# A change to a kernel

A Trainium2 kernel in raw Bass. Each change is traced through the code before it is run; then its result is given, and at the end why.

## The inputs

From the reference program:

~~~python
kernel_name = 'mk_adaln_d1_jaxref_r8_79fd5a'
_drawn_inputs = setup_inputs
def setup_inputs(seed: int=0):
    np.random.seed(seed)
    _w = jnp.asarray
    def _L0_attn_setup():
        import jax, jax.numpy as jnp
        import numpy as np
        B, S, E = (2, 256, 128)
        H, W_SIZE = (16, 128)
        D = E // H
        key = jax.random.key(seed)
        ks = jax.random.split(key, 7)
        std = 1.0 / np.sqrt(E)
        return {'x': jax.random.normal(ks[0], (B, S, E), dtype=jnp.float32), 'Wq': jax.random.normal(ks[1], (E, E), dtype=jnp.float32) * std, 'bq': jax.random.normal(ks[2], (E,), dtype=jnp.float32) * std, 'Wk': jax.random.normal(ks[3], (E, E), dtype=jnp.float32) * std, 'bk': jax.random.normal(ks[4], (E,), dtype=jnp.float32) * std, 'Wv': jax.random.normal(ks[5], (E, E), dtype=jnp.float32) * std, 'bv': jax.random.normal(ks[6], (E,), dtype=jnp.float32) * std}
    _L0_attn_in = _L0_attn_setup()
    def _L0_ffn_setup():
        import jax, jax.numpy as jnp
        import numpy as np
        D_MODEL = 128
        N_EXPERTS = 8
        TOP_K = 2
        FFN_HIDDEN = 4 * D_MODEL
        key = jax.random.key(seed)
        ks = jax.random.split(key, 6)
        def xavier(k, shape):
            fan_in, fan_out = (shape[-2], shape[-1])
            lim = jnp.sqrt(6.0 / (fan_in + fan_out))
            return jax.random.uniform(k, shape, jnp.float32, -lim, lim)
        x = jax.random.normal(ks[0], (4, 256, D_MODEL), jnp.float32)
        w_gate = xavier(ks[1], (N_EXPERTS, D_MODEL))
        W1 = xavier(ks[2], (N_EXPERTS, D_MODEL, FFN_HIDDEN))
        b1 = jnp.zeros((N_EXPERTS, FFN_HIDDEN), jnp.float32)
        W2 = xavier(ks[3], (N_EXPERTS, FFN_HIDDEN, D_MODEL))
        b2 = jnp.zeros((N_EXPERTS, D_MODEL), jnp.float32)
        return {'x': x, 'w_gate': w_gate, 'W1': W1, 'b1': b1, 'W2': W2, 'b2': b2}
    _L0_ffn_in = _L0_ffn_setup()
    _L0_c = _w((lambda *s: np.random.randn(*s).astype(np.float32) * 0.05)(32, 128))
    _L0_wmod = _w((lambda *s: np.random.randn(*s).astype(np.float32) * 0.05)(128, 6 * 128) * 128 ** (-0.5))
    _d = {'L0_attn_x': _L0_attn_in['x'], 'L0_attn_Wq': _L0_attn_in['Wq'], 'L0_attn_bq': _L0_attn_in['bq'], 'L0_attn_Wk': _L0_attn_in['Wk'], 'L0_attn_bk': _L0_attn_in['bk'], 'L0_attn_Wv': _L0_attn_in['Wv'], 'L0_attn_bv': _L0_attn_in['bv'], 'L0_ffn_w_gate': _L0_ffn_in['w_gate'], 'L0_ffn_W1': _L0_ffn_in['W1'], 'L0_ffn_b1': _L0_ffn_in['b1'], 'L0_ffn_W2': _L0_ffn_in['W2'], 'L0_ffn_b2': _L0_ffn_in['b2'], 'L0_c': _L0_c, 'L0_wmod': _L0_wmod}
    _x0 = _d['L0_attn_x']
    _d['L0_attn_x'] = jax.random.normal(jax.random.fold_in(jax.random.key(seed), 1), (32, 256, 128), dtype=_x0.dtype)
    del _x0
    return _d
def setup_inputs(seed=0):
    import zlib
    import numpy as np
    out = dict(_drawn_inputs(seed))
    spreads = {'L0_ffn_b1': (0.0, 0.764), 'L0_ffn_b2': (0.0, 0.611)}
    factors = {'L0_attn_bq': 8.0, 'L0_attn_bk': 8.0, 'L0_attn_bv': 8.0}
    for name, (base, spread) in spreads.items():
        noise = np.random.default_rng([zlib.crc32(name.encode()), seed]).standard_normal(out[name].shape)
        drawn = base * np.exp(spread * noise) if base else spread * noise
        out[name] = jnp.asarray(drawn.astype(out[name].dtype))
    for name, factor in factors.items():
        out[name] = (out[name] * factor).astype(out[name].dtype)
    return out
~~~

## The kernel

This version passes the check below. Parts that the changes do not touch are left out, as marked.

~~~python
from contextlib import ExitStack
import concourse.bass as bass
from concourse import mybir
P = 128
F32 = mybir.dt.float32
F32R = mybir.dt.float32r
BF16 = mybir.dt.bfloat16
I32 = mybir.dt.int32
ALU = mybir.AluOpType
ACT = mybir.ActivationFunctionType
AX_X = mybir.AxisListType.X
NB, S, E = 32, 256, 128
H, D = 16, 8
TOK = NB * S
WINDOW = 128
NBLK = S // WINDOW
HG = 4
GB = H // HG
CB = 2
CG = CB * GB
CT = CB * S
NT = CT // P
CHUNKS = NB // CB
GROUPS = CHUNKS * CG
R = S // H
C = S // R
CQ = C // 4
BODY = 2 * CG
BODIES = GROUPS // BODY
LAG = 16
SLOT = 32
SHIFT = 3 * D
NV = D + 1
EPS = 1e-5
MASKED = -1.0e30
U32 = mybir.dt.uint32
NE, TOPK = 8, 2
HID = 512
HC = HID // P
EXP = 2 * HID + HC + E
ROW = E + 2
TR = 256
REGION = TOK + TR
STEPS = -(-(TOPK * TOK + NE * (TR - 1)) // (4 * TR)) * 4
SU = 4
TAB_STEPS = 18
DVE_BIAS, DVE_SILU, DVE_WEIGHTS, DVE_MOD = 9, 21, 31, 51
def after(eng, sem, count):
    if not isinstance(count, int) or count > 0:
        eng.wait_ge(sem, count)
def live(i, n):
    return not isinstance(i, int) or 0 <= i < n
def over_groups(eng, slot):
    for g in range(BODY):
        slot(0, g)
    with eng.Fori(1, BODIES - 1) as it:
        for g in range(BODY):
            slot(it, g)
    for g in range(BODY):
        slot(BODIES - 1, g)
    for g in range(LAG):
        slot(BODIES, g)
NEWTON = 3
RSTD_STEPS = 3 + 3 * NEWTON
def rsqrt_guess(dve, sem, done, out, var, half):
    dve.tensor_scalar(half, var, EPS, None, ALU.add).then_inc(sem, 1)
    dve.wait_ge(sem, done + 1)
    dve.tensor_scalar(out.bitcast(I32), half.bitcast(I32), 1, None, ALU.logical_shift_right).then_inc(sem, 1)
    dve.wait_ge(sem, done + 2)
    dve.tensor_scalar(out.bitcast(I32), out.bitcast(I32), -1.0, float(0x5F3759DF - 2 ** 31), ALU.mult, ALU.add).then_inc(sem, 1)
def rsqrt_newton(dve, sem, done, k, out, half, tmp):
    done = done + 3 + 3 * k
    dve.wait_ge(sem, done)
    dve.tensor_tensor(tmp, out, out, ALU.mult).then_inc(sem, 1)
    dve.wait_ge(sem, done + 1)
    dve.scalar_tensor_tensor(out=tmp, in0=tmp, scalar=0.5, in1=half, op0=ALU.mult, op1=ALU.mult).then_inc(sem, 1)
    dve.wait_ge(sem, done + 2)
    dve.scalar_tensor_tensor(out=out, in0=tmp, scalar=-1.5, in1=out, op0=ALU.add, op1=ALU.mult).then_inc(sem, 1)
def over_steps(eng, step):
    bodies = STEPS // SU
    for u in range(SU):
        step(0, u)
    with eng.Fori(1, bodies - 1) as it:
        for u in range(SU):
            step(it, u)
    for u in range(SU):
        step(bodies - 1, u)
    step(bodies, 0)
def build(nc, x, wq, bq, wk, bk, wv, bv, w_gate, w1, b1, w2, b2, cond, wmod, out):
    with ExitStack() as ctx:
        def sb(name, shape, dt=F32):
            return ctx.enter_context(nc.sbuf_tensor(name, shape, dt))
        def passing(scope, name, shape, dt=F32):
            return scope.enter_context(nc.sbuf_tensor(name, shape, dt))
        def psum(name):
            return ctx.enter_context(nc.psum_tensor(name, [P, 512], F32))
        def sem(name):
            return ctx.enter_context(nc.semaphore(name))
        def dram(name, shape):
            return nc.dram_tensor(name, shape, F32, kind="Internal").ap()
# ... lines 101 to 109 left out
        pB = psum("pB")
        ident = sb("ident", [P, P])
# ... lines 112 to 144 left out
        nshift = sb("nshift", [P, 4, GB, HG, NBLK], F32R)
        nshiftT = sb("nshiftT", [HG * NBLK, 2, P], F32R)
# ... lines 147 to 260 left out
        s_nm = sem("s_nm")
        s_tm = sem("s_tm")
        s_tmcp = sem("s_tmcp")
        s_m = [sem("s_m0"), sem("s_m1")]
# ... lines 265 to 270 left out
        s_tocp = sem("s_tocp")
        s_mk = sem("s_mk")
        s_mkcp = sem("s_mkcp")
# ... lines 274 to 333 left out
        NLD = 8
        def hid_bank(r, c):
            bank = (pS1, pS2)[r][c // 2]
            return bank[:, (c % 2) * TR:(c % 2 + 1) * TR]
        def apart(eng, sem, count):
            if not isinstance(count, int):
                count = eng.to_reg(count)
                eng.wait_ge(s_ld, 16 * NLD)
            after(eng, sem, count)
# ... lines 343 to 346 left out
        def rows_of(ap, i, n=1):
            return ap[bass.ds(i, n)]
        @block.sync
        def _(sp):
# ... lines 351 to 358 left out
            def load_x_at(t, par):
                apart(sp, s_xn, NT * (t - 1))
                sp.dma_start(x_in[:, par, :, :].rearrange("p (b k) e -> p b k e", b=CB),
                             rows_of(x_tok, CB * t, CB).rearrange("b p k e -> p b k e")).then_inc(s_x[par], 16)
# ... lines 363 to 380 left out
            def store_v(u):
                apart(sp, s_v, u + 1)
                sp.dma_start(rows_of(v_rows, u).rearrange("o (a p) e -> p (o a) e", p=P),
                             v_tok[:, :, :]).then_inc(s_vst, 16)
            def load_v(u, par):
                apart(sp, s_pv, CG * (u - 1))
                apart(sp, s_mk, CB * (u - 1))
                apart(sp, s_vst, 16 * (u + 1))
                heads = rows_of(v_rows, u).rearrange("o t e -> (o t e)").rearrange(
                    "(h k p d) -> k p h d", k=NBLK, p=P, d=D)
                for k in range(NBLK):
                    sp.dma_start(v_slot[:, par, k, :, :, 0:D].rearrange("p g h d -> p (g h) d"),
                                 heads[k]).then_inc(s_vr, 16)
            def spread_q(u, par):
                apart(sp, s_q, CQ * (u + 1))
                apart(sp, s_s2, CG * HG * (u - 1))
                for h in range(HG):
                    rows = slice(SLOT * h, SLOT * h + SLOT)
                    sp.dma_start(q_diag[rows, par, :, h, :].bitcast(F32),
                                 q_pack[rows, :, :].bitcast(F32)).then_inc(s_qb, 16)
# ... lines 401 to 404 left out
            def slot(it, g):
                G, T, s = BODY * it + g, 2 * it + g // CG, g % CG
                par = (g // CG) % 2
                if s == 2 and live(T + 2, CHUNKS):
                    load_x_at(T + 2, par)
                if live(G - 1, GROUPS):
                    apart(sp, s_tmcp, G)
                    gp = (g - 1) % BODY
                    for h in range(HG):
                        row = SLOT * h + SHIFT
                        sp.dma_start(
                            q_diag[row:row + 1, gp // CG, gp % CG, h, :].bitcast(F32).rearrange("o (k i) -> o k i", k=NBLK),
                            nshiftT[NBLK * h:NBLK * h + NBLK, (g - 1) % 2, :].bitcast(F32)).then_inc(s_m[(g - 1) % 2], 16)
                if s == 1 and live(T + 1, CHUNKS) and live(T, CHUNKS):
                    store_v(T + 1)
                if s == 4 and live(T + 1, CHUNKS) and live(T, CHUNKS):
                    load_v(T + 1, 1 - par)
                if s == 5 and live(T + 1, CHUNKS) and live(T, CHUNKS):
                    spread_q(T + 1, 1 - par)
                if g % GB == 2 and live(GB * it + g // GB - 2, NB):
                    B = GB * it + g // GB - 2
                    apart(sp, s_h2, B)
                    sp.dma_start(cs_all[:, :, :], rows_of(mod_rows, B)[:, 3:5, :].broadcast_to([P, 2, E])).then_inc(s_cs, 16)
                if g % GB == 1:
                    B = GB * it + g // GB
# ... lines 430 to 439 left out
            def B_par(g):
                return (g // GB) % 2
# ... lines 442 to 447 left out
            def tile_load(it, u):
                st = SU * it + u
                if not live(st, STEPS):
                    return
                row = sp.value_load(table[0:1, 0, bass.ds(st, 1)], min_val=0, max_val=NE * REGION - TR)
                apart(sp, s_yout, NBLK * (st - SU + 1))
                sp.dma_start(xs[:, u, :, :],
                             x_expert[bass.ds(row, TR)].rearrange("(a p) w -> p a w", p=P)).then_inc(s_xs[u], 16)
            over_steps(sp, tile_load)
            sp.wait_ge(s_ysc, 16 * NBLK * STEPS)
            def last_load(t, r, n):
                apart(sp, s_fs[r], 16 * n)
                for k in range(TOPK):
                    sp.dma_start(fin_y[:, r, k, :, :],
                                 y_token[k * TOK:(k + 1) * TOK].rearrange("(t a p) e -> t p a e", a=NT, p=P)[
                                     bass.ds(t, 1)].rearrange("t p a e -> p (t a) e")).then_inc(s_fl[r], 16)
                sp.dma_start(fin_x[:, r, :, :].rearrange("p (b k) e -> p b k e", b=CB),
                             rows_of(x_mid_tok, CB * t, CB).rearrange("b p k e -> p b k e")).then_inc(s_fl[r], 16)
                sp.dma_start(fin_gb[:, r, :, :], rows_of(mod_rows, CB * t, CB)[:, 5, :].rearrange(
                    "(o b) e -> o b e", o=1).broadcast_to([P, CB, E])).then_inc(s_fl[r], 16)
            def last_store(t, r):
                apart(sp, s_fc, t + 1)
                sp.dma_start(rows_of(out_tok, CB * t, CB).rearrange("b p k e -> p b k e"),
                             fin_x[:, r, :, :].rearrange("p (b k) e -> p b k e", b=CB)).then_inc(s_fs[r], 16)
            last_load(0, 0, 0)
            with sp.Fori(0, CHUNKS // 2 - 1) as it:
                last_load(2 * it + 1, 1, it)
                last_store(2 * it, 0)
                last_load(2 * it + 2, 0, it + 1)
                last_store(2 * it + 1, 1)
            last_load(CHUNKS - 1, 1, CHUNKS // 2 - 1)
            last_store(CHUNKS - 2, 0)
            last_store(CHUNKS - 1, 1)
            for r in range(2):
                sp.wait_ge(s_fs[r], 16 * CHUNKS // 2)
        @block.gpsimd
        def _(pool):
            pool.memset(c_in[:, :], 0.0).then_inc(s_pool0, 1)
            pool.memset(bias_lhs[:, :, :, :], 0.0).then_inc(s_pool0, 1)
            pool.memset(q_diag[:, :, :, :, :].bitcast(F32).rearrange("p a g h i -> p (a g h i)"), 0.0).then_inc(s_pool0, 1)
            pool.memset(ident[:, :], 0.0).then_inc(s_pool0, 1)
            pool.memset(tri[:, :, :], 1.0).then_inc(s_pool0, 1)
            pool.memset(neg[:, :, :], 0.0).then_inc(s_pool0, 1)
            pool.memset(nfloor[:, :], 0.0).then_inc(s_pool0, 1)
            pool.memset(v_slot[:, :, :, :, :, :].rearrange("p a k g h d -> p (a k g h d)"), 0.0).then_inc(s_pool0, 1)
            pool.iota(row_id[:, :], pattern=[[0, 1]], base=0, channel_multiplier=1).then_inc(s_pool0, 1)
            pool.wait_ge(s_pool0, 9)
            pool.memset(v_slot[:, :, :, :, :, D:D + 1].rearrange("p a k g h d -> p (a k g h) d"), 1.0).then_inc(s_pool0, 1)
            pool.affine_select(out=ident[:, :], in_=ident[:, :], compare_op=ALU.not_equal, fill=1.0, base=0,
                               pattern=[[-1, P]], channel_multiplier=1).then_inc(s_pool0, 1)
            pool.affine_select(out=tri[:, 0, :], in_=tri[:, 0, :], compare_op=ALU.is_ge, fill=0.0, base=0,
                               pattern=[[-1, P]], channel_multiplier=1).then_inc(s_pool0, 1)
            pool.affine_select(out=tri[:, 1, :], in_=tri[:, 1, :], compare_op=ALU.is_ge, fill=0.0, base=-1,
                               pattern=[[1, P]], channel_multiplier=-1).then_inc(s_pool0, 1)
# ... lines 502 to 507 left out
            pool.wait_ge(s_pool0, 16)
            pool.tensor_copy(identb[:, :], ident[:, :]).then_inc(s_pool0, 1)
            pool.tensor_copy(before_b[:, :], tri[:, 1, :]).then_inc(s_pool0, 1)
            pool.memset(ones_b[:, :], 1.0).then_inc(s_pool0, 1)
# ... lines 512 to 525 left out
            def slot(it, g):
                G, T, s = BODY * it + g, 2 * it + g // CG, g % CG
                par = (g // CG) % 2
                if live(G - 2, GROUPS):
# ... lines 530 to 546 left out
                if g % GB == 3 and live(GB * it + g // GB - 1, NB):
                    B = GB * it + g // GB - 1
                    b = (g // GB - 1) % 2
                    apart(pool, s_mkcp, B + 1)
                    apart(pool, s_e, B + 1)
                    for k in range(NBLK):
# ... lines 553 to 555 left out
                    apart(pool, s_f1, NBLK * (B + 1))
                    apart(pool, s_tocp, GB * (B + 1))
                    rows = o_rows[:, b, :, :, :].rearrange("p k h v -> p (k h v)")
                    pool.tensor_tensor(rows, rows, o_tmp[:, :, :, :].rearrange("p k h v -> p (k h v)"),
                                       ALU.add).then_inc(s_f2, 1)
                if g % GB == 0 and live(GB * it + g // GB - 2, NB):
                    B = GB * it + g // GB - 2
# ... lines 563 to 596 left out
            def scatter_y(it, u):
                st = SU * it + u - 1
                if not live(st, STEPS):
                    return
                apart(pool, s_yout, NBLK * (st + 1))
                apart(pool, s_dest, st + 1)
                apart(pool, s_ysc, 16 * NBLK * st)
                for k in range(NBLK):
                    pool.indirect_dma_start(y_token[:, :], bass.IndirectOffsetOnAxis(ap=dest[:, (u - 1) % SU, k:k + 1], axis=0),
                                            y_out[:, (u - 1) % 2, k, :], None).then_inc(s_ysc, 16)
            over_steps(pool, scatter_y)
            def last_gate(t, r):
                apart(pool, s_fa, t + 1)
                y = fin_y[:, r, 0, :, :].rearrange("p (b k) e -> p b k e", b=CB)
                pool.tensor_tensor(y, y, fin_gb[:, r, :, :].unsqueeze(2).broadcast_to([P, CB, NBLK, E]),
                                   ALU.mult).then_inc(s_fb, 1)
            with pool.Fori(0, CHUNKS // 2) as it:
                last_gate(2 * it, 0)
                last_gate(2 * it + 1, 1)
        @block.vector
        def _(dve):
            dve0 = [0]
            def step(ins):
                dve0[0] += 1
                ins.then_inc(s_dve0, 1)
                dve.wait_ge(s_dve0, dve0[0])
# ... lines 623 to 657 left out
            for n in range(2):
                view = pP[0][:, n * P:(n + 1) * P].rearrange("p (c d) -> p c d", d=D)
                scale = float(D) ** -0.5 if n == 0 else 1.0
                step(dve.memset(w_slot[:, n, :, SHIFT:SLOT], 0.0))
                for part in range(3):
# ... lines 663 to 685 left out
            def layer_stats(t, par, n):
                dve.wait_ge(s_x[par], 16 * (n + 1))
                after(dve, s_aggr, NT * t)
                for a in range(NT):
                    dve.bn_stats(stats[:, a, :], x_in[:, par, a, :]).then_inc(s_stats, 1)
            def layer_mean(t):
                apart(dve, s_stats, NT * (t + 1))
                apart(dve, s_off, t)
                for a in range(NT):
                    dve.bn_aggr(mean_var[:, a, :], stats[:, a, :]).then_inc(s_aggr, 1)
            def layer_guess(t):
                dve.wait_ge(s_aggr, NT * (t + 1))
                after(dve, s_xn, NT * t)
                rsqrt_guess(dve, s_rstd, RSTD_STEPS * t, rstd[:, :], mean_var[:, :, 1], half_var[:, :])
            def layer_newton(t, k):
                rsqrt_newton(dve, s_rstd, RSTD_STEPS * t, k, rstd[:, :], half_var[:, :], r_tmp[:, :])
            def layer_offset(t):
                dve.wait_ge(s_rstd, RSTD_STEPS * (t + 1))
                dve.scalar_tensor_tensor(out=mean_off[:, :], in0=mean_var[:, :, 0], scalar=-1.0, in1=rstd[:, :],
                                         op0=ALU.mult, op1=ALU.mult).then_inc(s_off, 1)
            def layer_terms(t, par, n):
                layer_stats(t, par, n)
                layer_mean(t)
                layer_guess(t)
                for k in range(NEWTON):
                    layer_newton(t, k)
                layer_offset(t)
            def values(u):
                dve.wait_ge(s_pB, (CQ + 1) * u + 1)
                after(dve, s_vst, 16 * u)
                dve.tensor_tensor(v_tok[:, :, :], pP[1][:, :].rearrange("p (a e) -> p a e", a=NT),
                                  bv_all[:, :].unsqueeze(1).broadcast_to([P, NT, E]), ALU.add).then_inc(s_v, 1)
            def pack(u, n, i, par):
# ... lines 719 to 729 left out
                dve.scalar_tensor_tensor(out=dst, in0=rounded[:, n, :, :].bitcast(F32), scalar=low_mask[:, n:n + 1],
                                         in1=pP[n][:, :].rearrange("p (c n) -> p c n", c=4),
                                         op0=ALU.mult, op1=ALU.add).then_inc(s_q if n == 0 else s_k, 1)
            def batch_stats(B, b):
                dve.wait_ge(s_fin, B + 1)
                after(dve, s_aggr2, NBLK * B)
                for k in range(NBLK):
                    dve.bn_stats(stats2[:, k, :], x_new[:, b, k, :]).then_inc(s_stats2, 1)
            def batch_mean(B):
                apart(dve, s_stats2, NBLK * (B + 1))
                apart(dve, s_off2, B)
                for k in range(NBLK):
                    dve.bn_aggr(mean_var2[:, k, :], stats2[:, k, :]).then_inc(s_aggr2, 1)
            def batch_guess(B):
                dve.wait_ge(s_aggr2, NBLK * (B + 1))
                after(dve, s_n2, NBLK * B)
                rsqrt_guess(dve, s_rstd2, RSTD_STEPS * B, rstd2[:, :], mean_var2[:, :, 1], half_var2[:, :])
            def batch_newton(B, k):
                rsqrt_newton(dve, s_rstd2, RSTD_STEPS * B, k, rstd2[:, :], half_var2[:, :], r_tmp2[:, :])
            def batch_offset(B):
                dve.wait_ge(s_rstd2, RSTD_STEPS * (B + 1))
                dve.scalar_tensor_tensor(out=mean_off2[:, :], in0=mean_var2[:, :, 0], scalar=-1.0, in1=rstd2[:, :],
                                         op0=ALU.mult, op1=ALU.mult).then_inc(s_off2, 1)
            def take_logits(B):
                dve.wait_ge(s_lg, B + 1)
                dve.tensor_copy(logits[:, :, :].rearrange("p k x -> p (k x)"), pO[:, S:S + NBLK * NE]).then_inc(s_lgc, 1)
            def largest(B):
                apart(dve, s_lgc, B + 1)
                for k in range(NBLK):
                    dve.max(top[:, k, :], logits[:, k, :]).then_inc(s_mx, 1)
            def largest_at(B):
                apart(dve, s_mx, NBLK * (B + 1))
                for k in range(NBLK):
                    dve.max_index(top_at[:, k, :], top[:, k, :], logits[:, k, :]).then_inc(s_ix, 1)
                after(dve, s_eg, B)
                dve.tensor_tensor(top_arg[:, :, :], top[:, :, :], top[:, :, 0:1].broadcast_to([P, NBLK, NE]),
                                  ALU.subtract).then_inc(s_ein, 1)
                dve.wait_ge(s_ix, NBLK * (B + 1))
                dve.tensor_copy(top_atf[:, :, :], top_at[:, :, 0:TOPK]).then_inc(s_ixf, 1)
            def mark_chosen(B):
                dve.wait_ge(s_ixf, B + 1)
                for k in range(NBLK):
                    dve.tensor_tensor(chosen[:, k, :, :], expert_id[:, :].unsqueeze(1).broadcast_to([P, TOPK, NE]),
                                      top_atf[:, k, :].unsqueeze(2).broadcast_to([P, TOPK, NE]), ALU.is_equal).then_inc(s_oh, 1)
                dve.wait_ge(s_oh, NBLK * (B + 1))
                dve.tensor_tensor(chosen_b[:, :, :], chosen[:, :, 0, :], chosen[:, :, 1, :], ALU.add).then_inc(s_ch, 1)
            def places(B):
                dve.wait_ge(s_pre, B + 1)
                dve.tensor_tensor(place[:, :, :], pO[:, S:S + NBLK * NE].rearrange("p (k x) -> p k x", k=NBLK),
                                  next_row[:, :].unsqueeze(1).broadcast_to([P, NBLK, NE]), ALU.add).then_inc(s_pos, 1)
                dve.wait_ge(s_pos, 2 * B + 1)
                dve.tensor_tensor(next_row[:, :], pO[:, S + NBLK * NE:S + (NBLK + 1) * NE], next_row[:, :],
                                  ALU.add).then_inc(s_pos, 1)
            def chosen_places(B):
                for k in range(NBLK):
                    dve.tensor_tensor(place_of[:, k, :, :], chosen[:, k, :, :],
                                      place[:, k, :].unsqueeze(1).broadcast_to([P, TOPK, NE]), ALU.mult).then_inc(s_prod, 1)
            def rows_f(B):
                dve.wait_ge(s_prod, NBLK * (B + 1))
                dve.tensor_reduce(row_f[:, :, :].rearrange("p k e -> p (k e)"),
                                  place_of[:, :, :, :].rearrange("p k e x -> p (k e) x"), AX_X, ALU.add).then_inc(s_rowf, 1)
            def rows_i(B, b):
                dve.wait_ge(s_rowf, B + 1)
                dve.tensor_copy(row_i[:, b, :, :], row_f[:, :, :]).then_inc(s_row, 1)
            def gate_sums(B):
                dve.wait_ge(s_eg, B + 1)
                dve.tensor_reduce(gate_sum[:, :], top_exp[:, :, :], AX_X, ALU.add).then_inc(s_gsum, 1)
            def gate_inverse(B):
                dve.wait_ge(s_gsum, B + 1)
                dve.reciprocal(gate_inv[:, :], gate_sum[:, :]).then_inc(s_ginv, 1)
            def gates(B, b):
                dve.wait_ge(s_ginv, B + 1)
                dve.tensor_tensor(h2_rows[:, b, :, :, E + 1].rearrange("p e k -> p k e"), top_exp[:, :, 0:TOPK],
                                  gate_inv[:, :].unsqueeze(2).broadcast_to([P, NBLK, TOPK]), ALU.mult).then_inc(s_gate, 1)
# ... lines 804 to 810 left out
            def slot(it, g):
# ... lines 812 to 814 left out
                def maxima(h):
                    dve.wait_ge(s_s1, HG * G + h + 1)
                    dve.tensor_reduce(row_max[:, g % 2, h, :], pS1[h % 2][:, :].rearrange("p (k j) -> p k j", k=NBLK),
                                      AX_X, ALU.max).then_inc(s_red, 1)
# ... lines 819 to 830 left out
                if j == 3 and live(B - 2, NB):
                    batch_newton(B - 2, 1)
                if s == 5 and live(T + 2, CHUNKS):
                    layer_mean(T + 2)
                if s == 6 and live(T + 2, CHUNKS):
                    layer_offset(T + 2)
                if live(G, GROUPS):
# ... lines 838 to 840 left out
                if j == 0 and live(B - 1, NB):
                    dve.wait_ge(s_nm, GB * B)
                    after(dve, s_f1, NBLK * (B - 2))
                    dve.tensor_scalar(e_arg[:, (g // GB - 1) % 2, :],
                                      nshift[:, (g // GB - 1) % 4, :, :, :].bitcast(F32).rearrange("p g h k -> p (g h k)"),
                                      0.0, None, ALU.min).then_inc(s_earg, 1)
                if j == 2 and live(B - 3, NB):
                    largest_at(B - 3)
# ... lines 849 to 851 left out
                if j == 3 and live(B - 2, NB):
                    batch_newton(B - 2, 2)
                if s == 5 and live(T + 2, CHUNKS):
                    layer_guess(T + 2)
                if live(G, GROUPS):
# ... lines 857 to 866 left out
                if j == 1 and live(B - 2, NB):
                    batch_stats(B - 2, b)
                if s == 5 and live(T + 2, CHUNKS):
                    layer_newton(T + 2, 0)
                if j == 0 and live(B - 2, NB):
# ... lines 872 to 874 left out
                if live(G, GROUPS):
                    maxima(3)
                    dve.wait_ge(s_red, HG * G + HG)
                    dve.scalar_tensor_tensor(out=nshift[:, (g // GB) % 4, g % GB, :, :], in0=row_max[:, g % 2, :, :],
                                             scalar=-1.0, in1=nfloor[:, :].unsqueeze(1).broadcast_to([P, HG, NBLK]),
                                             op0=ALU.mult, op1=ALU.min).then_inc(s_nm, 1)
                if prep and 1 <= s <= CQ:
                    pack(T + 1, 0, s - 1, 1 - par)
# ... lines 883 to 886 left out
                if j == 2 and live(B - 2, NB):
                    batch_newton(B - 2, 0)
                if s == 4 and live(T + 2, CHUNKS):
                    layer_stats(T + 2, par, it + 1)
                if s == 5 and live(T + 2, CHUNKS):
                    layer_newton(T + 2, 1)
                    layer_newton(T + 2, 2)
# ... lines 894 to 900 left out
            def entry(ins):
                tab[0] += 1
                ins.then_inc(s_tab, 1)
                dve.wait_ge(s_tab, tab[0])
# ... lines 905 to 920 left out
            entry(dve.tensor_scalar(step_lim[:, :], step_lim[:, :], last_tile[:, 0:1], None, ALU.add))
            entry(dve.tensor_tensor(step_row[:, :], step_row[:, :], step_lim[:, :], ALU.min))
            entry(dve.tensor_scalar(step_row[:, :], step_row[:, :], float(TR), None, ALU.mult))
            entry(dve.scalar_tensor_tensor(out=step_row[:, :], in0=step_expert[:, :], scalar=float(REGION),
# ... lines 925 to 931 left out
            def weights(st, r):
                e = dve.value_load(table[0:1, 1, bass.ds(st, 1)], min_val=0, max_val=NE - 1)
                after(dve, s_y, st - SU + 1)
                after(dve, s_ysum, st - SU + 1)
                dve.tensor_copy(w_ring[:, r, :], experts[:, bass.ds(e, 1), :].rearrange("p o n -> p (o n)")).then_inc(s_w, 1)
            def turned(st, r, x):
                dve.wait_ge(s_xt, st + 1)
                dve.tensor_copy(xsT[:, r, :], pB[:, 0:TR]).then_inc(s_xtc, 1)
                after(dve, s_ysc, 16 * NBLK * (st - SU + 1))
                dve.tensor_copy(dest[:, x, :], xs[:, x, :, E]).then_inc(s_dest, 1)
            weights(0, 0)
            turned(0, 0, 0)
            def expert_step(it, u):
                st = SU * it + u
                if live(st + 1, STEPS):
                    weights(st + 1, (u + 1) % SU)
                    turned(st + 1, (u + 1) % 2, (u + 1) % SU)
                if live(st - 1, STEPS):
                    r = (u - 1) % 2
                    dve.wait_ge(s_y, st)
                    after(dve, s_yout, NBLK * (st - 2))
                    dve.tensor_tensor(y_sum[:, r, :, :], pO[:, 0:NBLK * E].rearrange("p (k e) -> p k e", k=NBLK),
                                      w_ring[:, (u - 1) % SU, 2 * HID + HC:EXP].unsqueeze(1).broadcast_to([P, NBLK, E]),
                                      ALU.add).then_inc(s_ysum, 1)
            over_steps(dve, expert_step)
            def last_sum(t, r, n):
                dve.wait_ge(s_fl[r], 64 * (n + 1))
                dve.tensor_tensor(fin_y[:, r, 0, :, :], fin_y[:, r, 0, :, :], fin_y[:, r, 1, :, :], ALU.add).then_inc(s_fa, 1)
            def last_add(t, r):
                dve.wait_ge(s_fb, t + 1)
                dve.tensor_tensor(fin_x[:, r, :, :], fin_x[:, r, :, :], fin_y[:, r, 0, :, :], ALU.add).then_inc(s_fc, 1)
            with dve.Fori(0, CHUNKS // 2) as it:
                for r in range(2):
                    last_sum(2 * it + r, r, it)
                    last_add(2 * it + r, r)
        @block.scalar
        def _(act):
            act.wait_ge(s_ld, 16 * NLD)
            act.activation(c_exp[:, :], c_in[:, :], ACT.Exp, scale=-1.0).then_inc(s_act0, 1)
            def modulate(u):
                act.wait_ge(s_pA, (CQ + 1) * u + 1)
                after(act, s_pB, (CQ + 1) * u)
                for b in range(CB):
                    act.activation(hT[:, b * S:(b + 1) * S], pP[0][:, b * S:(b + 1) * S], ACT.Identity,
                                   scale=scaleT[:, 0, bass.ds(CB * u + b, 1)],
                                   bias=shiftT[:, 0, bass.ds(CB * u + b, 1)]).then_inc(s_hT, 1)
            def round_piece(u, n, i):
                act.wait_ge(s_pB if n else s_pA, (CQ + 1) * u + 2 + i)
                act.activation(rounded[:, n, :, :].rearrange("p c n -> p (c n)"), pP[n][:, :],
                               ACT.Copy).then_inc(s_rk if n else s_rq, 1)
            def normalise(t, par):
                act.wait_ge(s_off, t + 1)
                after(act, s_pA, (CQ + 1) * (t - 1) + 1)
                for a in range(NT):
                    act.activation(xn[:, a, :], x_in[:, par, a, :], ACT.Identity, scale=rstd[:, a:a + 1],
                                   bias=mean_off[:, a:a + 1]).then_inc(s_xn, 1)
            normalise(0, 0)
            act.wait_ge(s_dve0, DVE_MOD)
            modulate(0)
            for i in range(CQ):
                round_piece(0, 0, i)
                round_piece(0, 1, i)
            normalise(1, 1)
            def slot(it, g):
                G, T, s = BODY * it + g, 2 * it + g // CG, g % CG
                par = (g // CG) % 2
                B, j = GB * it + g // GB, g % GB
                b = (g // GB) % 2
                prep = live(T + 1, CHUNKS) and live(T, CHUNKS)
                batch = GB * it + (g - 4) // GB
                b4 = ((g - 4) // GB) % 2
                def exponentials(h):
                    act.wait_ge(s_s2, HG * (G - 2) + h + 1)
                    if h == 0:
                        after(act, s_pv, G - 3)
                    act.activation(probs[:, g % 2, h, :], pS2[h % 2][:, :], ACT.Exp).then_inc(s_exp, 1)
                if live(G - 4, GROUPS):
                    act.wait_ge(s_to, G - 3)
                    if g % GB == 0:
                        after(act, s_fin, batch - 1)
                    act.copy(o_rows[:, b4, :, HG * (g % GB):HG * (g % GB) + HG, :],
                             pB[:, 0:NBLK * P].rearrange("p (k h m) -> p k h m", k=NBLK, h=HG)[:, :, :, 0:NV]).then_inc(s_tocp, 1)
                if j == 1 and live(B - 3, NB):
                    act.wait_ge(s_h2t, B - 2)
                    act.copy(h2T[:, :], pO[:, S:2 * S]).then_inc(s_h2c, 1)
                if live(G - 2, GROUPS):
                    exponentials(0)
                if prep and 2 <= s <= CQ + 1:
                    round_piece(T + 1, 1, s - 2)
                if live(G - 1, GROUPS):
                    act.wait_ge(s_tm, G)
                    after(act, s_m[(g - 1) % 2], 16 * HG * (BODY // 2 * it + (g - 1) // 2))
                    act.copy(nshiftT[:, (g - 1) % 2, :], pB[0:HG * NBLK, 0:P]).then_inc(s_tmcp, 1)
                if live(G - 2, GROUPS):
                    exponentials(1)
                if prep and s == 0:
                    modulate(T + 1)
                if prep and 1 <= s <= CQ:
                    round_piece(T + 1, 0, s - 1)
                if live(G - 2, GROUPS):
                    exponentials(2)
                if live(G - 4, GROUPS) and j == 3:
                    act.wait_ge(s_mk, batch + 1)
                    after(act, s_f1, NBLK * (batch - 1))
                    act.copy(o_mask[:, b4, :, :, :].rearrange("p k h v -> p (k h v)"),
                             pB[:, 0:NBLK * H * NV]).then_inc(s_mkcp, 1)
                if live(G - 3, GROUPS):
                    act.wait_ge(s_pv, G - 2)
                    after(act, s_to, G - 4)
                    act.copy(oT[:, (g - 3) % 2, :], pO[:, 0:S]).then_inc(s_ot, 1)
                if live(G - 2, GROUPS):
                    exponentials(3)
                if j == 0 and live(B - 3, NB):
                    act.wait_ge(s_off2, B - 2)
                    after(act, s_h2, B - 3)
                    for k in range(NBLK):
                        act.activation(h2f[:, k, :], x_new[:, (g // GB - 3) % 2, k, :], ACT.Identity, scale=rstd2[:, k:k + 1],
                                       bias=mean_off2[:, k:k + 1]).then_inc(s_n2, 1)
                if s == 6 and live(T + 2, CHUNKS):
                    normalise(T + 2, par)
                if j == 1 and live(B - 3, NB):
                    q = (g // GB - 3) % 2
                    act.copy(h2_rows[:, q, 1, :, 0:E], h2_rows[:, q, 0, :, 0:E]).then_inc(s_dup, 1)
                if j == 2 and live(B - 3, NB):
                    act.wait_ge(s_ein, B - 2)
# ... lines 1057 to 1080 left out
        def _(pe):
            pe.wait_ge(s_pool0, 17)
            pe.wait_ge(s_dve0, DVE_SILU)
            for n in range(3):
                pe.transpose(pP[0][:, n * P:(n + 1) * P], w_nat[:, n, :], ident[:, :])
            pe.transpose(pP[0][:, 3 * P:4 * P], c_in[:, :], ident[:, :]).then_inc(s_pe0, 1)
            pe.wait_ge(s_dve0, DVE_WEIGHTS)
            for half in range(2):
                pe.matmul(pP[half][0:NB, 0:3 * E], siluT[:, :], wmod_sb[:, 3 * half:3 * half + 3, :].rearrange("k m e -> k (m e)"),
                          start=True, stop=True)
            for half in range(2):
                for m in range(2):
                    last = pe.matmul(pB[:, (2 * half + m) * NB:(2 * half + m + 1) * NB], wmod_sb[:, 3 * half + m, :],
                                     siluT[:, :], start=True, stop=True)
            last.then_inc(s_pe0, 1)
            pe.wait_ge(s_dve0, DVE_MOD - 2)
            pe.wait_ge(s_ldx, 16 * (NE + 4))
            pe.transpose(pP[0][:, 0:NE * HC], b1_rows[:, :], ident[0:NE * HC, 0:NE * HC])
            pe.transpose(pP[0][:, NE * HC:NE * HC + NE], wg_rows[:, :], ident[0:NE, 0:NE]).then_inc(s_pe0, 1)
            pe.wait_ge(s_dve0, DVE_MOD)
            def tokens(u):
                pe.wait_ge(s_xn, NT * (u + 1))
                after(pe, s_q, CQ * u)
                for a in range(NT):
                    last = pe.transpose(pP[0][:, a * P:(a + 1) * P], xn[:, a, :], ident[:, :])
                last.then_inc(s_pA, 1)
            def values(u):
                pe.wait_ge(s_hT, CB * (u + 1))
                after(pe, s_k, CQ * u)
                for a in range(NT):
                    last = pe.matmul(pP[1][:, a * P:(a + 1) * P], hT[:, a * P:(a + 1) * P], wvT[:, :], start=True, stop=True)
                last.then_inc(s_pB, 1)
            def project(u, n, i):
                if n == 0:
                    pe.wait_ge(s_hT, CB * (u + 1))
                    after(pe, s_q, CQ * u + i)
                else:
                    pe.wait_ge(s_v, u + 1)
                    after(pe, s_k, CQ * u + i)
# ... lines 1120 to 1122 left out
                for c in range(4):
                    for h in range(HG):
                        last = pe.matmul(pP[n][SLOT * h:SLOT * h + SLOT, c * P:(c + 1) * P].rearrange("p (g r) -> p g r", r=R),
                                         w_slot[:, n, 4 * i + c, :], heads[:, h], start=False, stop=(c == 3),
                                         skip_group_check=True)
                last.then_inc(s_pB if n else s_pA, 1)
            tokens(0)
            values(0)
# ... lines 1131 to 1133 left out
            def slot(it, g):
                G, T, s = BODY * it + g, 2 * it + g // CG, g % CG
                B, j = GB * it + g // GB, g % GB
                par = (g // CG) % 2
                prep = live(T + 1, CHUNKS) and live(T, CHUNKS)
                def scores(h):
                    if s == 0 and h == 0:
                        pe.wait_ge(s_qb, 16 * HG * (T + 1))
                        pe.wait_ge(s_k, CQ * (T + 1))
                    after(pe, s_red, HG * G + h - 1)
                    for k in range(NBLK):
                        pe.matmul(pS1[h % 2][:, k * S:(k + 1) * S], q_diag[:, par, s, h, k * P:(k + 1) * P],
                                  k_pack[:, par, s, :], start=True, stop=False, skip_group_check=True)
                        o = k * S + (1 - k) * P
                        last = pe.matmul(pS1[h % 2][:, o:o + P], identb[:, :], neg[:, k, :], start=False, stop=True,
                                         skip_group_check=True)
                    last.then_inc(s_s1, 1)
                def shifted_scores(h):
                    g2 = (g - 2) % BODY
                    if h == 0:
                        pe.wait_ge(s_m[g % 2], 16 * HG * (BODY // 2 * it + (g - 2) // 2 + 1))
                    after(pe, s_exp, HG * (G - 2) + h - 1)
                    for k in range(NBLK):
                        last = pe.matmul(pS2[h % 2][:, k * S:(k + 1) * S], k_pack[:, g2 // CG, g2 % CG, k * P:(k + 1) * P],
                                         q_diag[:, g2 // CG, g2 % CG, h, :], start=True, stop=True)
                    last.then_inc(s_s2, 1)
                if live(G - 4, GROUPS):
                    pe.wait_ge(s_ot, G - 3)
                    if g % GB == 0:
                        after(pe, s_mkcp, B - 1)
                    else:
                        after(pe, s_tmcp, min(G - 1, GROUPS) if isinstance(G, int) else G - 1)
                    for k in range(NBLK):
                        last = pe.transpose(pB[:, k * P:(k + 1) * P], oT[:, (g - 4) % 2, k * P:(k + 1) * P], ident[:, :])
                    last.then_inc(s_to, 1)
                after(pe, s_ot, min(G - 3, GROUPS) if isinstance(G, int) else G - 3)
                if j == 1 and live(B - 3, NB):
                    pe.wait_ge(s_h2, B - 2)
                    for k in range(NBLK):
                        last = pe.transpose(pO[:, S + k * P:S + (k + 1) * P], h2_rows[:, (g // GB - 3) % 2, 0, k, 0:E],
                                            ident[:, :])
                    last.then_inc(s_h2t, 1)
                if j == 2 and live(B - 3, NB):
                    pe.wait_ge(s_h2c, B - 2)
                    for k in range(NBLK):
                        last = pe.matmul(pO[:, S + k * NE:S + (k + 1) * NE], h2T[:, k * P:(k + 1) * P], wgT[:, :],
                                         start=True, stop=True)
                    last.then_inc(s_lg, 1)
                if j == 3 and live(B - 3, NB):
                    pe.wait_ge(s_ch, B - 2)
                    first, second = chosen_b[:, 0, :], chosen_b[:, 1, :]
                    pre = [pO[:, S + n * NE:S + (n + 1) * NE] for n in range(NBLK + 1)]
                    pe.matmul(pre[0], before_b[:, :], first, start=True, stop=True)
                    pe.matmul(pre[1], before_b[:, :], second, start=True, stop=False)
                    pe.matmul(pre[1], ones_b[:, :], first, start=False, stop=True)
                    pe.matmul(pre[2], ones_b[:, :], first, start=True, stop=False)
                    pe.matmul(pre[2], ones_b[:, :], second, start=False, stop=True).then_inc(s_pre, 1)
                if live(G, GROUPS):
                    scores(0)
                if live(G - 2, GROUPS):
                    shifted_scores(0)
                if live(G - 1, GROUPS):
                    pe.wait_ge(s_nm, G)
                    after(pe, s_tocp, G - 3)
                    pe.transpose(pB[0:HG * NBLK, 0:P],
                                 nshift[:, ((g - 1) // GB) % 4, (g - 1) % GB, :, :].bitcast(F32).rearrange("p h k -> p (h k)"),
                                 ident[:, :]).then_inc(s_tm, 1)
                if live(G, GROUPS):
                    scores(1)
                if live(G - 2, GROUPS):
                    shifted_scores(1)
                if prep and s == 0:
                    tokens(T + 1)
                if prep and 1 <= s <= CQ:
                    project(T + 1, 0, s - 1)
                if live(G, GROUPS):
                    scores(2)
                if live(G - 2, GROUPS):
                    shifted_scores(2)
                if j == 3 and live(B - 1, NB):
                    g4 = (g - 7) % BODY
                    after(pe, s_tmcp, min(G, GROUPS) if isinstance(G, int) else G)
                    pe.wait_ge(s_tocp, G - 3)
                    for k in range(NBLK):
                        heads = v_slot[:, g4 // CG, 1 - k, g4 % CG:g4 % CG + GB, :, 0:NV].rearrange("p g h v -> p (g h) v")
                        last = pe.matmul(pB[:, k * H * NV:(k + 1) * H * NV].rearrange("p (h v) -> p h v", v=NV),
                                         tri[:, k, :], heads, start=True, stop=True)
                    last.then_inc(s_mk, 1)
# ... lines 1222 to 1228 left out
                if live(G - 3, GROUPS):
                    g3 = (g - 3) % BODY
                    pe.wait_ge(s_aff, 2 * (G - 2))
                    after(pe, s_ot, G - 3)
# ... lines 1233 to 1239 left out
                if live(G, GROUPS):
                    scores(3)
                if live(G - 2, GROUPS):
                    shifted_scores(3)
                if prep and s == 0:
                    values(T + 1)
# ... lines 1246 to 1248 left out
            def turn(st, r, n):
                pe.wait_ge(s_xs[r], 16 * (n + 1))
                after(pe, s_xtc, st)
                for k in range(NBLK):
                    last = pe.transpose(pB[:, k * P:(k + 1) * P], xs[:, r, k, 0:E], ident[:, :])
                last.then_inc(s_xt, 1)
            turn(0, 0, 0)
# ... lines 1256 to 1258 left out
                def hidden(c):
                    if c == 0:
                        pe.wait_ge(s_w, st + 1)
                        pe.wait_ge(s_xtc, st + 1)
                        after(pe, s_gelu, HC * (st - 1))
                    pe.matmul(hid_bank(r, c), w_ring[:, u, c * P:(c + 1) * P], xsT[:, r, :],
                              start=True, stop=True).then_inc(s_hid, 1)
# ... lines 1266 to 1284 left out
_INS = ["L0_attn_x", "L0_attn_Wq", "L0_attn_bq", "L0_attn_Wk", "L0_attn_bk", "L0_attn_Wv", "L0_attn_bv",
        "L0_ffn_w_gate", "L0_ffn_W1", "L0_ffn_b1", "L0_ffn_W2", "L0_ffn_b2", "L0_c", "L0_wmod"]
_OUTS = [((NB, S, E), "float32")]
def kernel(**inputs):
# ... lines 1289 to 1294 left out
    for name in _INS:
        a = _np.ascontiguousarray(inputs[name])
        arrays[f"in_{name}_dram"] = a
        args.append(nc.dram_tensor(f"in_{name}_dram", a.shape, _mybir.dt.from_np(a.dtype), kind="ExternalInput").ap())
    for i, (shape, dtype) in enumerate(_OUTS):
        dt = _mybir.dt.from_np(_np.dtype(dtype))
        args.append(nc.dram_tensor(f"out_{i}_dram", shape, dt, kind="ExternalOutput").ap())
# ... lines 1302 to 1305 left out
~~~

## The check

Each version is built for the chip and then run in the instruction-level simulator with its race detector on. The run must end, and the outputs must be finite and agree with the reference within bounds. A version can fail by a data race, a semaphore race, a deadlock, NaN or inf, wrong values, a read of memory that it has not written, or a refusal by the build. The simulator fills memory that was never written with NaN and refuses most reads of bytes that still belong to an earlier tile.

## Change 1, to the kernel above

~~~diff
--- before.py
+++ after.py
@@ -470,14 +470,13 @@
                 sp.dma_start(rows_of(out_tok, CB * t, CB).rearrange("b p k e -> p b k e"),
                              fin_x[:, r, :, :].rearrange("p (b k) e -> p b k e", b=CB)).then_inc(s_fs[r], 16)
             last_load(0, 0, 0)
+            last_load(1, 1, 0)
             with sp.Fori(0, CHUNKS // 2 - 1) as it:
-                last_load(2 * it + 1, 1, it)
-                last_store(2 * it, 0)
-                last_load(2 * it + 2, 0, it + 1)
-                last_store(2 * it + 1, 1)
-            last_load(CHUNKS - 1, 1, CHUNKS // 2 - 1)
-            last_store(CHUNKS - 2, 0)
-            last_store(CHUNKS - 1, 1)
+                for r in range(2):
+                    last_store(2 * it + r, r)
+                    last_load(2 * it + 2 + r, r, it + 1)
+            for r in range(2):
+                last_store(CHUNKS - 2 + r, r)
             for r in range(2):
                 sp.wait_ge(s_fs[r], 16 * CHUNKS // 2)
         @block.gpsimd
@@ -1005,6 +1004,12 @@
                     if h == 0:
                         after(act, s_pv, G - 3)
                     act.activation(probs[:, g % 2, h, :], pS2[h % 2][:, :], ACT.Exp).then_inc(s_exp, 1)
+                if live(G - 1, GROUPS):
+                    act.wait_ge(s_tm, G)
+                    after(act, s_m[(g - 1) % 2], 16 * HG * (BODY // 2 * it + (g - 1) // 2))
+                    act.copy(nshiftT[:, (g - 1) % 2, :], pB[0:HG * NBLK, 0:P]).then_inc(s_tmcp, 1)
+                if live(G - 2, GROUPS):
+                    exponentials(0)
                 if live(G - 4, GROUPS):
                     act.wait_ge(s_to, G - 3)
                     if g % GB == 0:
@@ -1014,14 +1019,8 @@
                 if j == 1 and live(B - 3, NB):
                     act.wait_ge(s_h2t, B - 2)
                     act.copy(h2T[:, :], pO[:, S:2 * S]).then_inc(s_h2c, 1)
-                if live(G - 2, GROUPS):
-                    exponentials(0)
                 if prep and 2 <= s <= CQ + 1:
                     round_piece(T + 1, 1, s - 2)
-                if live(G - 1, GROUPS):
-                    act.wait_ge(s_tm, G)
-                    after(act, s_m[(g - 1) % 2], 16 * HG * (BODY // 2 * it + (g - 1) // 2))
-                    act.copy(nshiftT[:, (g - 1) % 2, :], pB[0:HG * NBLK, 0:P]).then_inc(s_tmcp, 1)
                 if live(G - 2, GROUPS):
                     exponentials(1)
                 if prep and s == 0:
@@ -1157,12 +1156,27 @@
                         last = pe.matmul(pS2[h % 2][:, k * S:(k + 1) * S], k_pack[:, g2 // CG, g2 % CG, k * P:(k + 1) * P],
                                          q_diag[:, g2 // CG, g2 % CG, h, :], start=True, stop=True)
                     last.then_inc(s_s2, 1)
+                if live(G, GROUPS):
+                    scores(0)
+                if live(G - 1, GROUPS):
+                    pe.wait_ge(s_nm, G)
+                    after(pe, s_tocp, G - 4)
+                    if isinstance(G, int) and G < 5:
+                        after(pe, s_tmcp, G - 1)
+                    if j == 0:
+                        after(pe, s_mkcp, B - 1)
+                    pe.transpose(pB[0:HG * NBLK, 0:P],
+                                 nshift[:, ((g - 1) // GB) % 4, (g - 1) % GB, :, :].bitcast(F32).rearrange("p h k -> p (h k)"),
+                                 ident[:, :]).then_inc(s_tm, 1)
+                if live(G - 2, GROUPS):
+                    shifted_scores(0)
                 if live(G - 4, GROUPS):
                     pe.wait_ge(s_ot, G - 3)
-                    if g % GB == 0:
-                        after(pe, s_mkcp, B - 1)
-                    else:
-                        after(pe, s_tmcp, min(G - 1, GROUPS) if isinstance(G, int) else G - 1)
+                    after(pe, s_tmcp, min(G, GROUPS) if isinstance(G, int) else G)
+                    if not live(G - 1, GROUPS):
+                        pe.wait_ge(s_tocp, G - 4)
+                        if j == 0:
+                            pe.wait_ge(s_mkcp, B - 1)
                     for k in range(NBLK):
                         last = pe.transpose(pB[:, k * P:(k + 1) * P], oT[:, (g - 4) % 2, k * P:(k + 1) * P], ident[:, :])
                     last.then_inc(s_to, 1)
@@ -1188,16 +1202,6 @@
                     pe.matmul(pre[1], ones_b[:, :], first, start=False, stop=True)
                     pe.matmul(pre[2], ones_b[:, :], first, start=True, stop=False)
                     pe.matmul(pre[2], ones_b[:, :], second, start=False, stop=True).then_inc(s_pre, 1)
-                if live(G, GROUPS):
-                    scores(0)
-                if live(G - 2, GROUPS):
-                    shifted_scores(0)
-                if live(G - 1, GROUPS):
-                    pe.wait_ge(s_nm, G)
-                    after(pe, s_tocp, G - 3)
-                    pe.transpose(pB[0:HG * NBLK, 0:P],
-                                 nshift[:, ((g - 1) // GB) % 4, (g - 1) % GB, :, :].bitcast(F32).rearrange("p h k -> p (h k)"),
-                                 ident[:, :]).then_inc(s_tm, 1)
                 if live(G, GROUPS):
                     scores(1)
                 if live(G - 2, GROUPS):
~~~

### Trace

1. Hunks, in order.
 - SP tail: `last_load(1, 1, 0)` is hoisted and the loop becomes store then load (fin_x, fin_y, fin_gb, s_fl, s_fs, s_fc).
 - ACT slot: the `nshiftT` copy (s_tm, s_m, s_tmcp) moves first, then `exponentials(0)`, then the `o_rows` copy (s_to, s_tocp) and the `h2T` copy (s_h2t, s_h2c).
 - PE slot: `scores(0)`, the nshift transpose into pB and `shifted_scores(0)` move ahead of the oT transpose, with new waits on s_tocp, s_tmcp and s_mkcp.
 - PE: the old copies of those three are removed.

2. SP tail. CHUNKS is 16 and `it` runs 0..6. The order is load 0, load 1, then store 0, load 2 (n=1), store 1, load 3 (n=1). The middle trip it=3 gives store 6, load 8 (n=4), store 7, load 9 (n=4). The last, it=6, gives store 12, load 14 (n=7), store 13, load 15 (n=7), and stores 14 and 15 follow.
 Does each load wait for its buffer? `apart(sp, s_fs[r], 16 * n)` with n=4 for load 8 covers stores 0, 2, 4 and 6. Each store waits `s_fc >= t+1`, and last_add follows the gate and the sum through s_fb and s_fa, so fin_y and fin_gb are also finished.
 On s_fl, four DMAs give 64 per load, and the next load into r starts only after a store that depended on the full 64, so counts cannot mix. The first two loads had no wait between them before either. The last waits, 16*16/2 = 128, match eight stores per buffer. Closed.

3. pB, the nshift transpose (tm) in slot G. It writes pB[0:8, 0:128]. Earlier users are the oT transpose of slot G-1, which tocp reads, the mask product of a j==3 slot, which mkcp reads, and the previous tm.
 tocp in slot G handles group G-4 and brings s_tocp to G-3, so slot G-1 leaves it at G-4. `after(pe, s_tocp, G - 4)` is exact. In slot 20 the wait is 16, reached by slot 19's copy.
 In slots 1..4 that count is not positive, and `if isinstance(G, int) and G < 5` waits s_tmcp >= G-1 instead: 0, 1, 2, 3. In slot 5 PE has already waited s_tmcp >= 4 before slot 4's oT transpose. Closed.

4. pB, the mask product. In slot G with j==3 it brings s_mk to B. Slot 7 has B=1 and s_mk=1; slot 8 has B=2 and waits s_mkcp >= 1. Slot 128 has B=32 and waits 31, which ACT reaches in slot 127 (batch = 30, wait s_mk >= 31). Closed by `after(pe, s_mkcp, B - 1)`.

5. pB, the oT transpose in slot G. It must follow ACT's reading of tm: `after(pe, s_tmcp, min(G, GROUPS) ...)` waits for G, the count after slot G's own copy. The older users come before tm on PE's queue, whose matmuls complete in program order as the Trainium skill's TensorE page states.
 In the drain, G = 129..131 has no tm, and `pe.wait_ge(s_tocp, G - 4)` gives 125..127, each left by the preceding slot. No j==0 occurs there, since slot 132 has G-4 = 128 and is not live. The mask product of slot 131 waits s_tmcp >= 128 and s_tocp >= 128; slot 131 provides the latter. Closed.

6. Can PE and ACT stop each other? PE slot G now waits s_tmcp >= G before scores(1). ACT's copy is first in its slot and waits s_tm >= G, issued earlier on PE.
 It also needs ACT to finish slot G-1. Its `exponentials(3)` needs shifted_scores(3) of slot G-1, already issued. The s_m wait needs the DMAs of group G-3, which SP starts once s_tmcp reaches G-2.
 tm needs s_nm >= G, which DVE sets after maxima(3) of slot G-1, whose scores(3) is issued. exp(0) then needs shifted_scores(0), which stands before the oT wait. tocp needs s_to after that. No cycle appears in the printed lines; part of DVE's slot is left out.

7. nshiftT and q_diag. The copy into nshiftT keeps its s_m wait: for G=18 (it=1, g=2), 16*4*8 = 512, eight earlier groups of that parity. SP writes the shift row of group G-1 after s_tmcp >= G, which follows s_nm >= G and so every score of that group. The moved scores(0) keeps its s_qb and s_k waits at s==0 and its s_red wait. Closed.

8. pO, an order that the move might have carried. At j==1 ACT copies `pO[:, S:2 * S]` to h2T, and later in the same slot PE writes pO for group G-3.
 Before, h2T's copy stood ahead of exp(0) on ACT's FIFO queue, and shifted_scores(2), waiting s_exp >= 4(G-2)+1, thereby put it before the pO write. Now exp(0) comes first, so that chain no longer covers the copy. The write's printed waits are s_aff >= 2(G-2) and s_ot >= G-3; neither covers slot G's h2T copy.
 Does another wait on s_h2c stand there? Lines 1222 to 1228, directly ahead of the block, and 1233 to 1239 inside it are left out, so this cannot be settled from the print. The columns differ, but bank and quadrants are shared, which the Trainium skill's PSUM page names as a collision.
 At j==2 and j==3, the DVE reads of pO keep their relation to the s_red counts, since no DVE line moved.

9. The earlier writes into `pO[:, S:...]` keep `after(pe, s_ot, ...)` in front of them, which stays after the oT transpose. oT's slot reuse stays guarded by s_to >= G-4 and s_ot >= G-3. probs keeps `after(act, s_pv, G - 3)` inside exponentials(0). o_rows keeps its s_fin wait.
 The new operands are the old ones moved, so legality is unchanged. New register counts are few.

10. Weighing. Every pB handover has an exact count in the first slots, the loop and the drain, and the SP tail balances. The one open risk is step 8, a possible bank race at j==1 if the hidden lines hold no s_h2c wait; nothing printed establishes that they lack one. The riskiest new access is the early tm write into pB, closed by `after(pe, s_tocp, G - 4)` and the s_mkcp wait. The forecast is a pass.

Verdict before the run: it passes the check (chance of passing: 73 in 100).

### Result

The version passed the check.

## Why change 1 passed

A near version failed with a data race:

~~~text
PsumBankConflict: PSUM bank conflict (core 0): PE WRITE(pB) and the earlier Activation READ(pB) both use PSUM bank 7, partitions 0-31, and nothing orders them: the earlier instruction is Activation instruction #22 and engine PE is only synchronized with Activation instructions through #21.
Prior Instruction I-5192 : ACT TensorCopy wait:S[s_tm]>=1 out=[dt.float32r@nshiftT_set:[[256, 8], [1, 128]]] in=[dt.float32@pB_set:[[512, 8], [1, 128]]]  update:S[s_tmcp]++1
[cut]
~~~

From that version to this one:

~~~diff
--- before.py
+++ after.py
@@ -471,12 +471,11 @@
                              fin_x[:, r, :, :].rearrange("p (b k) e -> p b k e", b=CB)).then_inc(s_fs[r], 16)
             last_load(0, 0, 0)
+            last_load(1, 1, 0)
             with sp.Fori(0, CHUNKS // 2 - 1) as it:
-                last_load(2 * it + 1, 1, it)
-                last_store(2 * it, 0)
-                last_load(2 * it + 2, 0, it + 1)
-                last_store(2 * it + 1, 1)
-            last_load(CHUNKS - 1, 1, CHUNKS // 2 - 1)
-            last_store(CHUNKS - 2, 0)
-            last_store(CHUNKS - 1, 1)
+                for r in range(2):
+                    last_store(2 * it + r, r)
+                    last_load(2 * it + 2 + r, r, it + 1)
+            for r in range(2):
+                last_store(CHUNKS - 2 + r, r)
             for r in range(2):
                 sp.wait_ge(s_fs[r], 16 * CHUNKS // 2)
@@ -1163,4 +1162,6 @@
                     pe.wait_ge(s_nm, G)
                     after(pe, s_tocp, G - 4)
+                    if isinstance(G, int) and G < 5:
+                        after(pe, s_tmcp, G - 1)
                     if j == 0:
                         after(pe, s_mkcp, B - 1)
@@ -1173,4 +1174,8 @@
                     pe.wait_ge(s_ot, G - 3)
                     after(pe, s_tmcp, min(G, GROUPS) if isinstance(G, int) else G)
+                    if not live(G - 1, GROUPS):
+                        pe.wait_ge(s_tocp, G - 4)
+                        if j == 0:
+                            pe.wait_ge(s_mkcp, B - 1)
                     for k in range(NBLK):
                         last = pe.transpose(pB[:, k * P:(k + 1) * P], oT[:, (g - 4) % 2, k * P:(k + 1) * P], ident[:, :])
~~~

The riskiest access is the early transpose into `pB[0:HG * NBLK, 0:P]`, which must follow ACT's previous copy out of the same columns.

In the passing kernel it stood after `shifted_scores(0)`. In slot 2 that call waits on `s_m`, whose DMAs SP issues only after `apart(sp, s_tmcp, G)`, so PE indirectly waited for the first copy. Change 1 moves the transpose ahead of that call, and `after(pe, s_tocp, G - 4)` gives no wait through slot 4.

`if isinstance(G, int) and G < 5` with `after(pe, s_tmcp, G - 1)` restores the order: counts 1, 2, 3 in slots 2, 3, 4. From slot 5 the previous slot's oT transpose has already waited `s_tmcp` (4 in slot 4).

The near version lacks that line. Its message names the prior instruction I-5192, the copy that waits `S[s_tm]>=1`, which is slot 1's. The PE writer's own entry is cut; it is likely slot 2's transpose.

The rule is in the message and the Trainium skill's PSUM page: two engines on one bank and quadrant need an order.

On a chip. No chip run of this version is shown, and a pass in the simulator leaves that open.

The trace in hindsight. The forecast was right. Step 3 decided it: it recounts 0, 1, 2, 3 for slots 1 to 4 and 4 before slot 5, which matches the near version's fault. It does not name the `s_m` chain that gave the order before the move.

One claim is too narrow. Step 10 says the early write into pB is closed by `after(pe, s_tocp, G - 4)` and the s_mkcp wait, but the near version has both and still failed; in slot 2 only the `G < 5` line that step 3 cites closes it.

Step 8 correctly found that the `s_exp` chain no longer covers the h2T copy, and left the question to lines left out. The pass settles that something orders that pair for the checker; the line is not printed. Step 6 rests partly on left-out DVE lines, and the run ended without deadlock. The drain counts of step 5 hold: 125, 126, 127.

To carry over. When a PSUM write is moved ahead of a call that waits, list the orders that the wait gave indirectly, and recount the replacement waits in the first slots, where `G - 4` is not yet positive.
